# A change to a kernel

A Trainium2 kernel in Tile. Each change is traced through the code before it is run; then its result is given, and at the end why.

## The kernel

This version passes the check below. Parts that the changes do not touch are left out, as marked.

~~~python
import math
from contextlib import ExitStack
import concourse.bass as bass
import concourse.tile as tile
from concourse import mybir
from concourse._compat import with_exitstack
F32 = mybir.dt.float32
BF16 = mybir.dt.bfloat16
U32 = mybir.dt.uint32
I32 = mybir.dt.int32
AF = mybir.ActivationFunctionType
ALU = mybir.AluOpType
AX = mybir.AxisListType
ET = mybir.EngineType
P = 128
PSUM = bass.MemoryType.PSUM
DRAM = bass.MemoryType.DRAM
NPAIR = 28
RING = 16
META = 12
IN_RANGE = "worked out on the chip from counts that add up to the number of tokens"
def pair_path(ne=8):
    pairs = [(a, b) for a in range(ne) for b in range(a + 1, ne)]
    path, used = [(0, 1)], {(0, 1)}
    def go():
        if len(path) == len(pairs):
            return True
        for p in pairs:
            if p not in used and set(p) & set(path[-1]):
                path.append(p)
                used.add(p)
                if go():
                    return True
                path.pop()
                used.discard(p)
        return False
    assert go()
    return path
@with_exitstack
def kernel_body(
    ctx: ExitStack,
    tc: tile.TileContext,
    x: bass.AP,
    w_el: bass.AP,
    b_el: bass.AP,
    w_le: bass.AP,
    b_le: bass.AP,
    router_t: bass.AP,
    expert_w: bass.AP,
    basis: bass.AP,
    golay_t: bass.AP,
    square: bass.AP,
    orders: bass.AP,
    rows: bass.AP,
    out: bass.AP,
):
    nc = tc.nc
    E = x.shape[-1]
    H = E // 2
    L = w_el.shape[1]
    NE = expert_w.shape[0]
    KC = E // P
    TPT = 4
    BLK = TPT * P
    xf = x.rearrange("b s e -> (b s) e")
    of = out.rearrange("b s e -> (b s) e")
    N = xf.shape[0]
    NT = N // P
    NB = N // BLK
    EPS = 1e-5
    X = L + NE
    W2 = H + X
# ... lines 73 to 89 stand in the diff
    ord_sb = const.tile([NPAIR, 3 * NPAIR], F32, name="ord_sb")
    row_sb = const.tile([P, rows.shape[0]], F32, name="row_sb")
    base_r = row_sb[:, 0:NPAIR]
    dbase_r = row_sb[:, NPAIR : 2 * NPAIR]
    mem_r = row_sb[:, 2 * NPAIR : (2 + NE) * NPAIR].rearrange("p (e k) -> p e k", e=NE)
    cnt_r = row_sb[:, (2 + NE) * NPAIR :]
    iota_e = const.tile([P, NE], F32, name="iota_e")
    cum = const.tile([P, NPAIR], BF16, name="cum")
    tok = const.tile([P, NT], I32, name="tok")
    w_sb = const.tile([P, NE, KC, E], F32, name="w_sb")
    def rsqrt_of(pool, var, n: int, name: str):
        v = pool.tile([P, n], F32, name=f"{name}_v")
        nc.vector.tensor_scalar(v, var, EPS, None, ALU.add)
        y = pool.tile([P, n], F32, name=f"{name}_y")
        nc.vector.tensor_scalar(
            y.bitcast(I32), v.bitcast(I32), -0.5, 1597463007.0, ALU.mult, ALU.add
        )
        t = pool.tile([P, n], F32, name=f"{name}_t")
        for _ in range(3):
            nc.vector.tensor_mul(t, y, y)
            nc.vector.scalar_tensor_tensor(t, t, -0.5, v, ALU.mult, ALU.mult)
            nc.vector.scalar_tensor_tensor(y, t, 1.5, y, ALU.add, ALU.mult)
        return y
    def stats(pool, src, n: int, name: str):
        st = pool.tile([P, n, 6], F32, name=f"{name}_st")
        mv = pool.tile([P, n, 2], F32, name=f"{name}_mv")
        for j in range(n):
# ... lines 117 to 126 stand in the diff
            out=xt, in_=xf[b * BLK : (b + 1) * BLK, :].rearrange("(p j) e -> p j e", p=P)
        )
        return xt
    def setup():
        with tc.tile_pool(name="setup", bufs=1) as sp, tc.tile_pool(
            name="setup_ps", bufs=2, space=PSUM
        ) as ps:
            head = w_sb[:, NE - 1, 0:2, :]
            nc.sync.dma_start(
                out=head.rearrange("p t e -> p (t e)"),
                in_=xf[0:2, :].rearrange("(o t) e -> o (t e)", o=1).to_broadcast([P, 2 * E]),
# ... lines 138 to 140 left out
            nc.sync.dma_start(out=ident, in_=square[0])
            wel = sp.tile([P, KC, L], F32, name="wel")
            nc.sync.dma_start(out=wel, in_=w_el.rearrange("(c p) l -> p c l", p=P))
            rt = sp.tile([P, KC, NE], F32, name="rt")
            nc.sync.dma_start(out=rt, in_=router_t.rearrange("(c p) n -> p c n", p=P))
            nc.sync.dma_start(
                out=negb, in_=b_el.rearrange("(o l) -> o l", o=1).to_broadcast([P, L])
            )
            wl = sp.tile([96, E], F32, name="wl")
            nc.gpsimd.memset(wl, 0.0)
            for k in range(3):
                nc.sync.dma_start(out=wl[32 * k : 32 * k + L, :], in_=w_le)
                nc.sync.dma_start(
                    out=wl[32 * k + L : 32 * k + L + 1, :],
                    in_=b_le.rearrange("(o e) -> o e", o=1),
                )
            ht = sp.tile([L, 12], F32, name="ht")
            nc.sync.dma_start(out=ht, in_=golay_t)
            tri = sp.tile([P, P], F32, name="tri")
            nc.sync.dma_start(out=tri, in_=square[1])
            nc.sync.dma_start(out=ord_sb, in_=orders)
            nc.sync.dma_start(
                out=row_sb,
                in_=rows.rearrange("(o n) -> o n", o=1).to_broadcast([P, rows.shape[0]]),
            )
            mv, r = stats(sp, head, 2, "hd")
# ... lines 167 to 173 left out
            scales = (2, 4, 8, 16, 32)
            cnt = sp.tile([P, len(scales)], F32, name="cnt")
# ... lines 176 to 191 left out
            den = n * sum(v * v for v in lx) - sum(lx) ** 2
# ... lines 193 to 211 left out
            nc.gpsimd.iota(
                ki, pattern=[[1, 2], [2 * P, KC // 2]], base=0, channel_multiplier=2
# ... lines 214 to 244 left out
            for h in range(2):
                for i in range(2):
                    pc = ps.tile([P, H], F32, name="pc")
# ... lines 248 to 255 left out
                    nc.scalar.copy(cpm[:, 2 * h + i, 0:H], pc)
                for i in range(2):
                    pw = ps.tile([P, L], F32, name="pw")
                    for c in range(2):
                        nc.tensor.matmul(
                            pw,
                            cpm[:, 2 * h + c, i * P : (i + 1) * P],
# ... lines 263 to 266 left out
                    nc.scalar.copy(cpm[:, 2 * h + i, H : H + L], pw)
            wh = sp.tile([96, E], F32, name="wh")
            nc.vector.tensor_add(wh[:, 0:H], wl[:, 0:H], wl[:, H:E])
            nc.vector.tensor_sub(wh[:, H:E], wl[:, 0:H], wl[:, H:E])
            nc.vector.tensor_scalar(wh, wh, 0.5, None, ALU.mult)
            term = sp.tile([96, E], BF16, name="term")
            nc.vector.tensor_copy(term, wh)
            nc.vector.tensor_copy(wle3[0:32, :], term[0:32, :])
            for k in (1, 2):
                nc.vector.tensor_sub(wh, wh, term)
                nc.vector.tensor_copy(term, wh)
                nc.vector.tensor_copy(
                    wle3[32 * k : 32 * k + 32, :], term[32 * k : 32 * k + 32, :]
                )
            nc.vector.tensor_scalar(negb, negb, -1.0, None, ALU.mult)
            nc.vector.tensor_copy(ht_b, ht)
            nc.vector.tensor_copy(ident_b, ident)
            nc.vector.tensor_copy(tri_b, tri)
            nc.vector.memset(ones_b, 1.0)
            nc.vector.memset(cum, 0.0)
            for e in range(NE):
                nc.vector.memset(iota_e[:, e : e + 1], float(e))
            zero = sp.tile([P, 512], I32, name="zero")
            nc.gpsimd.memset(zero, 0)
            nl = NPAIR * N // P // 512
            nc.gpsimd.dma_start(
                out=lists.rearrange("(p a n) o -> p a (n o)", p=P, a=nl),
# ... lines 294 to 637 stand in the diff
            slot, code_i, 4, RING - 1, ALU.logical_shift_right, ALU.bitwise_and
# ... lines 639 to 648 stand in the diff
    aring = rings.tile([P, RING, E], F32, name="aring")
    wring = rings.tile([P, RING * 16], F32, name="wring")
    nc.vector.memset(wring, 0.0)
    class Tile:
        pass
    tiles = {}
    def gather(dst, src, idx, limit):
        nc.gpsimd.indirect_dma_start(
            out=dst,
            out_offset=None,
            in_=src,
            in_offset=bass.IndirectOffsetOnAxis(ap=idx, axis=0),
# ... lines 661 to 663 left out
    def fetch_tok(t: int):
        k = tiles[t] = Tile()
        k.tok = mp.tile([P, 1], I32, name="tok2")
        gather(k.tok, lists, addr[:, t : t + 1], NPAIR * N)
    def fetch_x(t: int):
        k = tiles[t]
        k.x = xgp.tile([P, E], F32, name="xg")
        gather(k.x, xf, k.tok, N)
        k.rec = mp.tile([P, META], F32, name="rec")
        gather(k.rec, recd, k.tok, N)
    def fetch_y(t: int):
        k = tiles[t]
        k.y = w2.tile([P, E], F32, name="yg", bufs=3)
        gather(k.y, yd, k.tok, N)
    def normalize(t: int):
        k = tiles[t]
        k.xn = w2.tile([P, E], F32, name="xn2")
        nc.vector.tensor_scalar(
            k.xn, k.x, k.rec[:, 10:11], k.rec[:, 11:12], ALU.subtract, ALU.mult
        )
    def turn(t: int):
        k = tiles[t]
        k.pt = ps_x.tile([P, KC * P], F32, name="pt2")
        for c in range(KC):
            nc.tensor.transpose(
                k.pt[:, c * P : (c + 1) * P], k.xn[:, c * P : (c + 1) * P], ident
# ... lines 690 to 698 left out
    def load_regs(i: int):
        for key, src, eng, top in (
            ("w", woff, ET.PE, NE - 1),
            ("a", slot, ET.Activation, RING - 1),
            ("d", slot, ET.DVE, RING - 1),
            ("c", wcol, ET.DVE, RING * 16 - 1),
        ):
            _, vals = nc.values_load_multi_w_load_instructions(
# ... lines 707 to 722 left out
    def product(i: int):
        xw = xws.pop(i)
        pe = ps_e.tile([P, E], F32, name="pe")
        e = regs.pop(("w", i))
        for c in range(KC):
            nc.tensor.matmul(
                pe.unsqueeze(1),
                xw[:, c, :],
                w_sb[:, bass.ds(e, 1), c, :],
                start=(c == 0),
                stop=(c == KC - 1),
            )
        acc = aring[:, bass.ds(regs.pop(("d", i)), 1), :]
        nc.vector.scalar_tensor_tensor(
            acc, pe.unsqueeze(1), wring[:, bass.ds(regs.pop(("c", i)), 1)], acc,
            ALU.mult, ALU.add,
        )
    def gate(t: int):
        acc = aring[:, t % RING, :]
        nc.scalar.activation(acc, acc, AF.Silu, bias=tiles[t].rec[:, 9:10])
    def combine(t: int):
        k = tiles[t]
        k.o = w2.tile([P, E], F32, name="o", bufs=3)
        nc.vector.tensor_add(k.o[:, 0:H], k.y[:, 0:H], k.y[:, H:E])
        nc.vector.tensor_sub(k.o[:, H:E], k.y[:, 0:H], k.y[:, H:E])
        nc.vector.tensor_mul(k.o, k.o, aring[:, t % RING, :])
        nc.vector.tensor_add(k.o, k.o, k.x)
    def put(t: int):
        k = tiles.pop(t)
        dma = nc.gpsimd.indirect_dma_start(
            out=of,
            out_offset=bass.IndirectOffsetOnAxis(ap=k.tok, axis=0),
            in_=k.o,
            in_offset=None,
            bounds_check=N - 1,
            oob_is_err=False,
        )
        tc.declare_no_dep(dma.ins, group="rows", reason="rows of their own")
        tc.add_to_no_dep_group("rows", dma.ins)
    LAST = NPAIR // 2
    AHEAD_R, AHEAD_X, AHEAD_N, AHEAD_T, TAKES = 8, 5, 3, 2, 3
# ... lines 764 to 771 stand in the diff
            if t < AHEAD_T:
                turn(t)
                enter(t)
        open_tile(0)
        for i in range(TAKES):
            take(i)
        for i in range(NI + 2 * LAST):
            t = i // 2
            f = t - LAST
            if i % 4 == 0 and i + 4 < NIP:
                load_regs(i + 4)
            if i % 2 == 0:
                if t + AHEAD_R < NT:
                    fetch_tok(t + AHEAD_R)
                if t + AHEAD_X < NT:
                    fetch_x(t + AHEAD_X)
                if 0 <= f + 2 < NT:
                    fetch_y(f + 2)
                if 0 <= f - 1 < NT:
                    put(f - 1)
                if t + AHEAD_N < NT:
                    normalize(t + AHEAD_N)
                if t + AHEAD_T < NT:
                    turn(t + AHEAD_T)
            elif t + 1 < NT:
# ... lines 797 to 799 left out
            if i % 2 == 0 and t + AHEAD_T < NT:
# ... lines 801 to 803 left out
            if i % 2 == 1 and 0 <= f < NT:
# ... lines 805 to 814 left out
):
# ... lines 816 to 818 left out
    E = L0_attn_x.shape[-1]
    N = L0_attn_x.shape[0] * L0_attn_x.shape[1]
    NE = L0_ffn_expert_weights.shape[0]
# ... lines 822 to 835 left out
    rank = [path.index(p) for p in pairs]
    before = np.array([[float(rj < rk) for rk in rank] for rj in rank])
# ... lines 838 to 840 left out
    base = np.arange(NPAIR) * float(N)
# ... lines 842 to 861 left out
        nc.dram_tensor(n, a.shape, mybir.dt.from_np(a.dtype), kind="ExternalInput").ap()
# ... lines 863 to 869 left out
~~~

## The check

Each version is built for the chip and then run in the instruction-level simulator with its race detector on. The run must end, and the outputs must be finite and agree with the reference within bounds. A version can fail by a data race, a semaphore race, a deadlock, NaN or inf, wrong values, a read of memory that it has not written, or a refusal by the build. The simulator fills memory that was never written with NaN and refuses most reads of bytes that still belong to an earlier tile. Tile gives a tile its slot at its first write; tiles of one tag take their slots in the order in which the code first writes them, while other ready work may be reordered; a deadlock over slots is found when the kernel is built.

## Change 1, to the kernel above

~~~diff
--- before.py
+++ after.py
@@ -73,17 +73,12 @@
     NI = 2 * NT + NPAIR - 1
     NIP = (NI + 3) // 4 * 4
     const = ctx.enter_context(tc.tile_pool(name="const", bufs=1))
+    bt = ctx.enter_context(tc.tile_pool(name="bt", bufs=1))
     dram = ctx.enter_context(tc.tile_pool(name="dram", bufs=1, space=DRAM))
     lists = dram.tile([NPAIR * N, 1], I32, name="lists")
     recd = dram.tile([N, META], F32, name="recd")
     yd = dram.tile([N, E], F32, name="yd")
-    p1 = ExitStack()
-    p1c = p1.enter_context(tc.tile_pool(name="p1c", bufs=1))
     ident = const.tile([P, P], F32, name="ident")
-    cpm = p1c.tile([P, KC, W2], F32, name="cpm")
-    negb = p1c.tile([P, L], F32, name="negb")
-    wle3 = p1c.tile([96, E], BF16, name="wle3")
-    ht_b = p1c.tile([L, 12], BF16, name="ht_b")
     ident_b = const.tile([P, P], BF16, name="ident_b")
     tri_b = const.tile([P, P], BF16, name="tri_b")
     ones_b = const.tile([P, P], BF16, name="ones_b")
@@ -117,10 +112,15 @@
             nc.vector.bn_stats(st[:, j, :], src[:, j, :])
             nc.vector.bn_aggr(mv[:, j, :], st[:, j, :])
         return mv, rsqrt_of(pool, mv[:, :, 1], n, name)
-    xin = p1.enter_context(tc.tile_pool(name="xin", bufs=3))
-    work = p1.enter_context(tc.tile_pool(name="work", bufs=2))
+    p1 = ExitStack()
+    xin = p1.enter_context(tc.tile_pool(name="xin", bufs=4))
     small = p1.enter_context(tc.tile_pool(name="small", bufs=3))
-    keep = p1.enter_context(tc.tile_pool(name="keep", bufs=1))
+    mid = p1.enter_context(tc.tile_pool(name="mid", bufs=1))
+    p1c = p1.enter_context(tc.tile_pool(name="p1c", bufs=1))
+    cpm = p1c.tile([P, KC, W2], F32, name="cpm")
+    negb = p1c.tile([P, L], F32, name="negb")
+    wle3 = p1c.tile([96, E], BF16, name="wle3")
+    ht_b = p1c.tile([L, 12], BF16, name="ht_b")
     def load_block(b: int):
         xt = xin.tile([P, TPT, E], F32, name="xt")
         nc.sync.dma_start(
@@ -294,344 +294,418 @@
                 in_=zero.unsqueeze(1).to_broadcast([P, nl, 512]),
             )
             nc.gpsimd.iota(tok, pattern=[[BLK, NB], [1, TPT]], base=0, channel_multiplier=TPT)
+    GT = 2 * TPT
+    NG = NT // GT
+    AHEAD_S, AHEAD_L, LATE = 11, 14, 13
+    rounds = [(t, 2 * GT) for t in range(0, NT - 2 * GT, 2 * GT)]
+    rounds += [(NT - 2 * GT, GT), (NT - GT, GT)]
     xts = {}
-    xts[0] = load_block(0)
+    for b in range(2):
+        xts[b] = load_block(b)
     setup()
-    xts[1] = load_block(1)
+    for b in range(2, 4):
+        xts[b] = load_block(b)
+    work = p1.enter_context(tc.tile_pool(name="work", bufs=2))
     ps_t = p1.enter_context(tc.tile_pool(name="ps_t", bufs=2, space=PSUM))
+    ps_e = p1.enter_context(tc.tile_pool(name="ps_e", bufs=1, space=PSUM))
+    ps_r = p1.enter_context(tc.tile_pool(name="ps_r", bufs=1, space=PSUM))
+    ps_g = p1.enter_context(tc.tile_pool(name="ps_g", bufs=2, space=PSUM))
     ps_y = p1.enter_context(tc.tile_pool(name="ps_y", bufs=2, space=PSUM))
-    ps_g = p1.enter_context(tc.tile_pool(name="ps_g", bufs=1, space=PSUM))
-    ps_w = p1.enter_context(tc.tile_pool(name="ps_w", bufs=1, space=PSUM))
-    cor3s = [keep.tile([P, TPT, 3, 32], BF16, name=f"cor3_{i}") for i in range(2)]
+    cor3s = [p1c.tile([P, GT, 3, 32], BF16, name=f"cor3_{i}") for i in range(2)]
     for c3 in cor3s:
         nc.vector.memset(c3, 0.0)
         nc.vector.memset(c3[:, :, :, L : L + 1], 1.0)
-    recs = [keep.tile([P, 2 * TPT, META], F32, name=f"rec{i}") for i in range(3)]
+    recs = [p1c.tile([P, 2 * GT, META], F32, name=f"rec{i}") for i in range(4)]
     for r in recs:
         nc.vector.memset(r, 0.0)
-    class Block:
+    rev = p1c.tile([P, NE], F32, name="rev")
+    nc.vector.tensor_scalar(rev, iota_e, -1.0, float(NE), ALU.mult, ALU.add)
+    base_b = p1c.tile([1, NPAIR], BF16, name="base_b")
+    nc.vector.tensor_copy(base_b, base_r[0:1, :])
+    class Group:
         pass
-    blocks = {}
-    def norm(b: int):
-        k = blocks[b] = Block()
-        xt = xts.pop(b)
-        rec = recs[(b // 2) % 3]
-        half = slice((b % 2) * TPT, (b % 2 + 1) * TPT)
-        mv, r = stats(small, xt, TPT, "ln")
-        nmr = small.tile([P, TPT], F32, name="nmr")
-        nc.vector.scalar_tensor_tensor(nmr, mv[:, :, 0], -1.0, r, ALU.mult, ALU.mult)
-        nc.vector.tensor_copy(rec[:, half, 10], mv[:, :, 0])
-        nc.vector.tensor_copy(rec[:, half, 11], r)
-        xn = work.tile([P, TPT, E], F32, name="xn")
-        for j in range(TPT):
-            nc.scalar.activation(
-                xn[:, j, :], xt[:, j, :], AF.Identity,
-                bias=nmr[:, j : j + 1], scale=r[:, j : j + 1],
-            )
-        k.pm = work.tile([P, TPT, E], F32, name="pm")
-        nc.gpsimd.tensor_tensor(k.pm[:, :, 0:H], xn[:, :, 0:H], xn[:, :, H:E], ALU.add)
-        nc.gpsimd.tensor_tensor(k.pm[:, :, H:E], xn[:, :, 0:H], xn[:, :, H:E], ALU.subtract)
-        k.ym = work.tile([P, TPT, 2, W2], F32, name="ym")
-        k.yo = work.tile([P, TPT, E], F32, name="yo")
-        k.pmt = {}
+    groups = [Group() for _ in range(NG)]
+    for s in range(NG):
+        groups[s].rec = recs[(s // 2) % 4][:, (s % 2) * GT : (s % 2 + 1) * GT, :]
+    xns, pts, pmts, pys, yos, exs = {}, {}, {}, {}, {}, {}
+    def bn(g: int):
+        k, j = groups[g // GT], g % GT
+        if j == 0:
+            k.st = small.tile([P, GT, 6], F32, name="st")
+            k.mv = small.tile([P, GT, 2], F32, name="mv")
+        nc.vector.bn_stats(k.st[:, j, :], xts[g // TPT][:, g % TPT, :])
+        nc.vector.bn_aggr(k.mv[:, j, :], k.st[:, j, :])
+    def scale(s: int):
+        k = groups[s]
+        v = small.tile([P, GT], F32, name="v")
+        y = small.tile([P, GT], F32, name="y")
+        t = small.tile([P, GT], F32, name="t")
+        r = k.rec[:, :, 11]
+        ops = [
+            lambda: nc.vector.tensor_scalar(v, k.mv[:, :, 1], EPS, None, ALU.add),
+            lambda: nc.vector.tensor_scalar(
+                y.bitcast(I32), v.bitcast(I32), -0.5, 1597463007.0, ALU.mult, ALU.add
+            ),
+        ]
+        for n in range(3):
+            ops += [
+                lambda: nc.vector.tensor_mul(t, y, y),
+                lambda: nc.vector.scalar_tensor_tensor(t, t, -0.5, v, ALU.mult, ALU.mult),
+                lambda to=(r if n == 2 else y): nc.vector.scalar_tensor_tensor(
+                    to, t, 1.5, y, ALU.add, ALU.mult
+                ),
+            ]
+        ops.append(lambda: nc.vector.tensor_copy(k.rec[:, :, 10], k.mv[:, :, 0]))
+        k.nmr = small.tile([P, GT], F32, name="nmr")
+        ops.append(
+            lambda: nc.vector.scalar_tensor_tensor(
+                k.nmr, k.mv[:, :, 0], -1.0, r, ALU.mult, ALU.mult
+            )
+        )
+        return ops
+    def norm(g: int):
+        k, j = groups[g // GT], g % GT
+        xns[g] = work.tile([P, E], F32, name="xn", bufs=3)
+        nc.scalar.activation(
+            xns[g], xts[g // TPT][:, g % TPT, :], AF.Identity,
+            bias=k.nmr[:, j : j + 1], scale=k.rec[:, j, 11:12],
+        )
     def transpose(g: int):
-        k, j = blocks[g // TPT], g % TPT
-        pt = ps_t.tile([P, KC, P], F32, name="pt")
+        xn = xns.pop(g)
+        pts[g] = ps_t.tile([P, KC, P], F32, name="pt")
         for c in range(KC):
-            nc.tensor.transpose(pt[:, c, :], k.pm[:, j, c * P : (c + 1) * P], ident)
-        k.pmt[j] = work.tile([P, KC, P], F32, name="pmt", bufs=3)
-        nc.scalar.copy(k.pmt[j], pt)
+            nc.tensor.transpose(pts[g][:, c, :], xn[:, c * P : (c + 1) * P], ident)
+    def fold(g: int):
+        pt = pts.pop(g)
+        pmts[g] = work.tile([P, KC, P], F32, name="pmt", bufs=LATE + 4)
+        u, v = pt[:, 0:2, :], pmts[g][:, 2:4, :]
+        nc.scalar.copy(v, pt[:, 2:4, :])
+        nc.vector.tensor_tensor(pmts[g][:, 0:2, :], u, v, ALU.add)
+        nc.vector.tensor_tensor(v, u, v, ALU.subtract)
+    def latents(g: int):
+        k, j = groups[g // GT], g % GT
+        if j == 0:
+            k.pex = ps_e.tile([P, GT, X], F32, name="pex")
+        for c in range(KC):
+            nc.tensor.matmul(
+                k.pex[:, j, :], pmts[g][:, c, :], cpm[:, c, H:W2],
+                start=(c == 0), stop=(c == KC - 1),
+            )
+    def code(s: int):
+        k = groups[s]
+        def take_ex():
+            for n, (t, size) in enumerate(rounds):
+                if t <= s * GT < t + size:
+                    if s * GT == t:
+                        exs[n] = work.tile([P, size, X], F32, name="ex")
+                    k.ex = exs[n][:, s * GT - t : (s + 1) * GT - t, :]
+            nc.scalar.copy(k.ex, k.pex)
+        def bits():
+            k.bits = small.tile([P, GT, L], BF16, name="bits")
+            nc.vector.tensor_tensor(
+                k.bits, k.ex[:, :, 0:L], negb.unsqueeze(1).to_broadcast([P, GT, L]), ALU.is_gt
+            )
+        def turn_bits():
+            k.bt = small.tile([L, GT, P], BF16, name="bt", bufs=2)
+            for h in range(0, GT, TPT):
+                pg = ps_g.tile([L, TPT, P], F32, name="pg")
+                for j in range(TPT):
+                    nc.tensor.matmul(
+                        pg[:, j, :], k.bits[:, h + j, :], ident_b, start=True, stop=True
+                    )
+                nc.scalar.copy(k.bt[:, h : h + TPT, :], pg)
+        def syndrome():
+            k.pg = ps_g.tile([P, GT, 12], F32, name="pg")
+            for j in range(GT):
+                nc.tensor.matmul(k.pg[:, j, :], k.bt[:, j, :], ht_b, start=True, stop=True)
+        def correct():
+            syn = small.tile([P, GT, 12], F32, name="syn")
+            nc.vector.tensor_scalar(syn, k.pg, 0.5, None, ALU.is_gt)
+            w = small.tile([P, GT], F32, name="w")
+            nc.vector.tensor_reduce(w, syn, AX.X, ALU.add)
+            fix = small.tile([P, GT, 12], BF16, name="fix")
+            nc.vector.scalar_tensor_tensor(
+                fix, w.unsqueeze(2).to_broadcast([P, GT, 12]), 3.5, syn, ALU.is_le, ALU.mult
+            )
+            k.c3 = cor3s[s % 2]
+            nc.vector.tensor_copy(
+                k.c3[:, :, :, 12:L],
+                k.bits[:, :, 12:L].unsqueeze(2).to_broadcast([P, GT, 3, L - 12]),
+            )
+            nc.vector.tensor_tensor(
+                k.c3[:, :, :, 0:12],
+                k.bits[:, :, 0:12].unsqueeze(2).to_broadcast([P, GT, 3, 12]),
+                fix.unsqueeze(2).to_broadcast([P, GT, 3, 12]),
+                ALU.not_equal,
+            )
+        def turn_word():
+            k.ct = small.tile([96, GT, P], BF16, name="ct", bufs=2)
+            for h in range(0, GT, TPT):
+                pg = ps_g.tile([96, TPT, P], F32, name="pg")
+                for j in range(TPT):
+                    nc.tensor.matmul(
+                        pg[:, j, :], k.c3[:, h + j, :, :].rearrange("p k l -> p (k l)"),
+                        ident_b, start=True, stop=True,
+                    )
+                nc.scalar.copy(k.ct[:, h : h + TPT, :], pg)
+        return [take_ex, bits, turn_bits, syndrome, correct, turn_word]
     def filt(g: int):
-        k, j = blocks[g // TPT], g % TPT
-        py = ps_y.tile([P, 2, 512], F32, name="py")
+        k, j = groups[g // GT], g % GT
+        pmt = pmts.pop(g)
+        py = pys[g] = ps_y.tile([P, E], F32, name="py")
+        nc.tensor.matmul(py, k.ct[:, j, :], wle3, start=True, stop=False)
         for h in range(2):
             for c in range(2):
                 nc.tensor.matmul(
-                    py[:, h, 0:W2],
-                    k.pmt[j][:, 2 * h + c, :],
-                    cpm[:, 2 * h + c, :],
-                    start=(c == 0),
-                    stop=(c == 1),
+                    py[:, h * H : (h + 1) * H],
+                    pmt[:, 2 * h + c, :],
+                    cpm[:, 2 * h + c, 0:H],
+                    start=False,
+                    stop=(h == 1 and c == 1),
                 )
-        nc.scalar.copy(k.ym[:, j, :, :], py[:, :, 0:W2])
-    sups = {}
-    def extras(b: int):
-        if b % 2 == 0:
-            sups[b // 2] = work.tile([P, 2 * TPT, X], F32, name="ex")
-        k = blocks[b]
-        k.ex = sups[b // 2][:, (b % 2) * TPT : (b % 2 + 1) * TPT, :]
-        nc.vector.tensor_add(k.ex, k.ym[:, :, 0, H:W2], k.ym[:, :, 1, H:W2])
-        k.bits = small.tile([P, TPT, L], BF16, name="bits")
-        nc.vector.tensor_tensor(
-            k.bits, k.ex[:, :, 0:L], negb.unsqueeze(1).to_broadcast([P, TPT, L]), ALU.is_gt
-        )
-    def code_a(b: int):
-        k = blocks[b]
-        pg = ps_g.tile([L, TPT, P], F32, name="pg")
-        for j in range(TPT):
-            nc.tensor.matmul(pg[:, j, :], k.bits[:, j, :], ident_b, start=True, stop=True)
-        k.bt = small.tile([L, TPT, P], BF16, name="bt")
-        nc.scalar.copy(k.bt, pg)
-    def code_b(b: int):
-        k = blocks[b]
-        pg = ps_g.tile([P, TPT, 12], F32, name="pg")
-        for j in range(TPT):
-            nc.tensor.matmul(pg[:, j, :], k.bt[:, j, :], ht_b, start=True, stop=True)
-        syn = small.tile([P, TPT, 12], F32, name="syn")
-        nc.vector.tensor_scalar(syn, pg, 0.5, None, ALU.is_gt)
-        w = small.tile([P, TPT], F32, name="w")
-        nc.vector.tensor_reduce(w, syn, AX.X, ALU.add)
-        fix = small.tile([P, TPT, 12], BF16, name="fix")
-        nc.vector.scalar_tensor_tensor(
-            fix, w.unsqueeze(2).to_broadcast([P, TPT, 12]), 3.5, syn, ALU.is_le, ALU.mult
-        )
-        k.c3 = cor3s[b % 2]
-        nc.vector.tensor_tensor(
-            k.c3[:, :, :, 0:12],
-            k.bits[:, :, 0:12].unsqueeze(2).to_broadcast([P, TPT, 3, 12]),
-            fix.unsqueeze(2).to_broadcast([P, TPT, 3, 12]),
-            ALU.not_equal,
-        )
-        nc.vector.tensor_copy(
-            k.c3[:, :, :, 12:L],
-            k.bits[:, :, 12:L].unsqueeze(2).to_broadcast([P, TPT, 3, L - 12]),
-        )
-    def code_c(b: int):
-        k = blocks[b]
-        pg = ps_g.tile([96, TPT, P], F32, name="pg")
-        for j in range(TPT):
-            nc.tensor.matmul(
-                pg[:, j, :], k.c3[:, j, :, :].rearrange("p k l -> p (k l)"), ident_b,
-                start=True, stop=True,
-            )
-        k.ct = small.tile([96, TPT, P], BF16, name="ct")
-        nc.scalar.copy(k.ct, pg)
-    def code_d(b: int, j: int):
-        k = blocks[b]
-        pw = ps_w.tile([P, E], F32, name="pw")
-        nc.tensor.matmul(pw, k.ct[:, j, :], wle3, start=True, stop=True)
-        nc.vector.tensor_add(
-            k.yo[:, j, :].rearrange("p (h n) -> p h n", h=2),
-            pw.rearrange("p (h n) -> p h n", h=2),
-            k.ym[:, j, :, 0:H],
-        )
-    def store(b: int):
-        nc.sync.dma_start(
-            out=yd[b * BLK : (b + 1) * BLK, :].rearrange("(p j) e -> p j e", p=P),
-            in_=blocks[b].yo,
-        )
-    S = 2 * TPT
-    def route_a(s: int):
-        ex = sups[s]
-        rec = recs[s % 3]
-        lg = ex[:, :, L:X]
-        mx = small.tile([P, S], F32, name="mx")
-        nc.vector.tensor_reduce(mx, lg, AX.X, ALU.max)
-        pb = small.tile([P, S, NE], F32, name="pb")
-        nc.vector.tensor_tensor(pb, lg, mx.unsqueeze(2).to_broadcast([P, S, NE]), ALU.subtract)
-        nc.scalar.activation(pb, pb, AF.Exp)
-        sm = small.tile([P, S], F32, name="sm")
-        nc.vector.tensor_reduce(sm, pb, AX.X, ALU.add)
-        nc.vector.reciprocal(sm, sm)
-        nc.vector.tensor_mul(pb, pb, sm.unsqueeze(2).to_broadcast([P, S, NE]))
-        top = small.tile([P, S, 8], F32, name="top")
-        idx = small.tile([P, S, 8], U32, name="idx")
-        for j in range(S):
-            nc.vector.max(top[:, j, :], pb[:, j, :])
-            nc.vector.max_index(idx[:, j, :], top[:, j, :], pb[:, j, :])
-        idf = small.tile([P, S, 2], F32, name="idf")
-        nc.vector.tensor_copy(idf, idx[:, :, 0:2])
-        den = small.tile([P, S], F32, name="den")
-        nc.vector.tensor_reduce(den, top[:, :, 0:2], AX.X, ALU.add)
-        nc.vector.tensor_scalar(den, den, 1e-6, None, ALU.add)
-        nc.vector.reciprocal(den, den)
-        wt = small.tile([P, S, 2], F32, name="wt")
-        nc.vector.tensor_mul(wt, top[:, :, 0:2], den.unsqueeze(2).to_broadcast([P, S, 2]))
-        pw = small.tile([P, S, 2], F32, name="pw")
-        nc.vector.tensor_mul(pw, top[:, :, 0:2], wt)
-        nc.vector.tensor_reduce(rec[:, :, 9], pw, AX.X, ALU.add)
-        io = iota_e.unsqueeze(1).to_broadcast([P, S, NE])
-        hot = small.tile([P, 2, S, NE], F32, name="hot")
-        wtd = small.tile([P, 2, S, NE], F32, name="wtd")
-        for n in range(2):
-            nc.vector.tensor_tensor(
-                hot[:, n], io, idf[:, :, n : n + 1].to_broadcast([P, S, NE]), ALU.is_equal
-            )
-            nc.vector.tensor_mul(
-                wtd[:, n], hot[:, n], wt[:, :, n : n + 1].to_broadcast([P, S, NE])
-            )
-        nc.vector.tensor_add(rec[:, :, 0:NE], wtd[:, 0], wtd[:, 1])
-        sel = small.tile([P, S, NE], F32, name="sel")
-        nc.vector.tensor_add(sel, hot[:, 0], hot[:, 1])
-        oh = small.tile([P, S, NPAIR], BF16, name="oh")
+    def evict(g: int):
+        b, j = g // TPT, g % TPT
+        if j == 0:
+            yos[b] = work.tile([P, TPT, E], F32, name="yo")
+        nc.scalar.copy(yos[b][:, j, :], pys.pop(g))
+        if j == TPT - 1:
+            nc.sync.dma_start(
+                out=yd[b * BLK : (b + 1) * BLK, :].rearrange("(p j) e -> p j e", p=P),
+                in_=yos.pop(b),
+            )
+    def route(n: int):
+        t0, S = rounds[n]
+        SN = [P, S, NE]
+        st = Group()
+        def new(name, shape, dt=F32):
+            full = [P, {S: 2 * GT}.get(shape[1], shape[1])] + list(shape[2:])
+            made = small.tile(full, dt, name=name, bufs=2 if name == "dst" else 1)
+            return made[:, 0 : shape[1]]
+        def wide(a):
+            return a.unsqueeze(2).to_broadcast(SN)
+        rv = rev.unsqueeze(1).to_broadcast(SN)
+        v = nc.vector
+        def begin():
+            st.ex = exs.pop(n)
+            st.rec = recs[(t0 // (2 * GT)) % 4][:, t0 % (2 * GT) : t0 % (2 * GT) + S, :]
+            st.mx = new("mx", [P, S])
+            v.tensor_reduce(st.mx, st.ex[:, :, L:X], AX.X, ALU.max)
+        def shift():
+            st.pb = new("pb", SN)
+            v.tensor_tensor(st.pb, st.ex[:, :, L:X], wide(st.mx), ALU.subtract)
+            nc.scalar.activation(st.pb, st.pb, AF.Exp)
+        def total():
+            st.sm = new("sm", [P, S])
+            v.tensor_reduce(st.sm, st.pb, AX.X, ALU.add)
+        ops = [
+            begin,
+            shift,
+            None,
+            total,
+            lambda: v.reciprocal(st.sm, st.sm),
+            lambda: v.tensor_mul(st.pb, st.pb, wide(st.sm)),
+        ]
+        def largest(src, hot):
+            def a():
+                st.m = new("m", [P, S])
+                v.tensor_reduce(st.m, getattr(st, src), AX.X, ALU.max)
+            def b():
+                st.eq = new("eq", SN)
+                v.tensor_tensor(st.eq, getattr(st, src), wide(st.m), ALU.is_equal)
+            def d():
+                st.at = new("at", [P, S])
+                v.tensor_reduce(st.at, st.eq, AX.X, ALU.max)
+            def e():
+                setattr(st, hot, new(hot, SN))
+                v.tensor_tensor(getattr(st, hot), rv, wide(st.at), ALU.is_equal)
+            return [a, b, lambda: v.tensor_mul(st.eq, st.eq, rv), d, e]
+        def rest():
+            st.pr = new("pr", SN)
+            v.scalar_tensor_tensor(st.pr, st.hot1, -2.0, st.pb, ALU.mult, ALU.add)
+        ops += largest("pb", "hot1") + [rest] + largest("pr", "hot2")
+        def chosen():
+            st.sel = new("sel", SN, BF16)
+            v.tensor_add(st.sel, st.hot1, st.hot2)
+        def probs():
+            st.sp = new("sp", SN)
+            v.tensor_mul(st.sp, st.pb, st.sel)
+        def norm_of():
+            st.den = new("den", [P, S])
+            v.tensor_reduce(st.den, st.sp, AX.X, ALU.add)
+        ops += [
+            chosen,
+            probs,
+            norm_of,
+            lambda: v.tensor_scalar(st.den, st.den, 1e-6, None, ALU.add),
+            lambda: v.reciprocal(st.den, st.den),
+        ]
+        def pair(d, at):
+            if d == 1:
+                st.oh = new("oh", [P, S, NPAIR], BF16)
+            v.tensor_mul(
+                st.oh[:, :, at : at + NE - d], st.sel[:, :, 0 : NE - d], st.sel[:, :, d:NE]
+            )
         at = 0
         for d in range(1, NE):
-            nc.vector.tensor_mul(
-                oh[:, :, at : at + NE - d], sel[:, :, 0 : NE - d], sel[:, :, d:NE]
-            )
+            ops.append(lambda d=d, at=at: pair(d, at))
             at += NE - d
-        nc.sync.dma_start(
-            out=recd[s * S * P : (s + 1) * S * P, :].rearrange(
-                "(h p j) m -> p h j m", h=2, p=P
-            ),
-            in_=rec.rearrange("p (h j) m -> p h j m", h=2),
-        )
-        return oh
-    def route_b(s: int, oh):
-        pr = ps_g.tile([P, S, NPAIR], F32, name="pg")
-        nc.tensor.matmul(
-            pr.rearrange("p s k -> p (s k)"), tri_b, oh.rearrange("p s k -> p (s k)"),
-            start=True, stop=False,
-        )
-        for i in range(S - 1):
+        A = S // 4
+        def quads():
+            st.q4 = small.tile([P, 4, NPAIR], BF16, name="q4", bufs=1)[:, 0:A]
+            with nc.allow_low_precision("counts up to 4"):
+                v.tensor_reduce(
+                    st.q4, st.oh.rearrange("p (a b) k -> p a k b", b=4), AX.X, ALU.add
+                )
+        def rank():
+            pr = st.pk = ps_r.tile([P, 2 * GT, NPAIR], F32, name="pk")[:, 0:S, :]
             nc.tensor.matmul(
-                pr[:, i + 1 :, :],
-                ones_b,
-                oh[:, i, :].unsqueeze(1).to_broadcast([P, S - 1 - i, NPAIR]),
-                start=False,
-                stop=False,
-            )
-        nc.tensor.matmul(
-            pr, ones_b, cum.unsqueeze(1).to_broadcast([P, S, NPAIR]), start=False, stop=True
-        )
-        place = small.tile([P, S, NPAIR], F32, name="place")
-        nc.vector.tensor_tensor(
-            place, pr, base_r.unsqueeze(1).to_broadcast([P, S, NPAIR]), ALU.add
-        )
-        nc.vector.tensor_mul(place, place, oh)
-        dst = small.tile([P, S], I32, name="dst")
-        dstf = small.tile([P, S], F32, name="dstf")
-        nc.vector.tensor_reduce(dstf, place, AX.X, ALU.add)
-        nc.vector.tensor_copy(dst, dstf)
-        more = small.tile([P, NPAIR], F32, name="more")
-        nc.vector.tensor_reduce(more, oh.rearrange("p s k -> p k s"), AX.X, ALU.add)
-        nc.vector.tensor_add(cum, cum, more)
-        for j in range(S):
+                pr.rearrange("p s k -> p (s k)"), tri_b, st.oh.rearrange("p s k -> p (s k)"),
+                start=True, stop=False,
+            )
+            p4 = pr.rearrange("p (a b) k -> p a b k", b=4)
+            o4 = st.oh.rearrange("p (a b) k -> p a b k", b=4)
+            for a in range(A - 1):
+                nc.tensor.matmul(
+                    pr[:, 4 * (a + 1) :, :],
+                    ones_b,
+                    st.q4[:, a, :].unsqueeze(1).to_broadcast([P, S - 4 * (a + 1), NPAIR]),
+                    start=False, stop=False,
+                )
+            for b in range(3):
+                nc.tensor.matmul(
+                    p4[:, :, b + 1 :, :],
+                    ones_b,
+                    o4[:, :, b : b + 1, :].to_broadcast([P, A, 3 - b, NPAIR]),
+                    start=False, stop=False,
+                )
+            nc.tensor.matmul(
+                pr, ones_b[0:1, :], base_b.unsqueeze(1).to_broadcast([1, S, NPAIR]),
+                start=False, stop=False,
+            )
+            nc.tensor.matmul(
+                pr, ones_b, cum.unsqueeze(1).to_broadcast([P, S, NPAIR]),
+                start=False, stop=True,
+            )
+        def place():
+            st.pl = new("pl", [P, S, NPAIR])
+            v.tensor_mul(st.pl, st.pk, st.oh)
+        def where():
+            st.dst = new("dst", [P, S], I32)
+            with nc.allow_low_precision("whole numbers"):
+                v.tensor_reduce(st.dst, st.pl, AX.X, ALU.add)
+        def scatter(j):
             dma = nc.gpsimd.indirect_dma_start(
                 out=lists,
-                out_offset=bass.IndirectOffsetOnAxis(ap=dst[:, j : j + 1], axis=0),
-                in_=tok[:, s * S + j : s * S + j + 1],
+                out_offset=bass.IndirectOffsetOnAxis(ap=st.dst[:, j : j + 1], axis=0),
+                in_=tok[:, t0 + j : t0 + j + 1],
                 in_offset=None,
                 bounds_check=NPAIR * N - 1,
                 oob_is_err=False,
             )
             tc.declare_no_dep(dma.ins, group="lists", reason="rows of their own")
             tc.add_to_no_dep_group("lists", dma.ins)
+        def more():
+            st.mo = small.tile([P, NPAIR], F32, name="mo", bufs=1)
+            v.tensor_reduce(st.mo, st.q4.rearrange("p a k -> p k a"), AX.X, ALU.add)
+        weights = [
+            lambda: v.tensor_mul(st.rec[:, :, 0:NE], st.sp, wide(st.den)),
+            lambda: v.tensor_mul(st.sp, st.sp, st.rec[:, :, 0:NE]),
+            lambda: v.tensor_reduce(st.rec[:, :, 9], st.sp, AX.X, ALU.add),
+            lambda: nc.sync.dma_start(
+                out=recd[t0 * P : (t0 + S) * P, :].rearrange(
+                    "(h p j) m -> p h j m", h=S // TPT, p=P
+                ),
+                in_=st.rec.rearrange("p (h j) m -> p h j m", h=S // TPT),
+            ),
+        ]
+        ops += [quads, rank]
+        ops += weights if n + 1 < len(rounds) else []
+        ops += [None, place, where]
+        ops += [lambda j=j: scatter(j) for j in range(S)]
+        ops += [more, lambda: v.tensor_add(cum, cum, st.mo)]
+        ops += weights if n + 1 == len(rounds) else []
+        return ops
     def load_expert(e: int):
         nc.sync.dma_start(
             out=w_sb[:, e, :, :], in_=expert_w[e].rearrange("(c p) o -> p c o", p=P)
         )
-    norm(0)
-    transpose(0)
-    ohs = {}
-    for b in range(NB + 2):
-        if b + 2 < NB:
-            xts[b + 2] = load_block(b + 2)
-        if 1 <= b <= NE:
-            load_expert(b - 1)
-        if b + 1 < NB:
-            norm(b + 1)
-        for j in range(TPT):
-            g = b * TPT + j
-            if g + 1 < NT:
-                transpose(g + 1)
-            if g < NT:
-                filt(g)
-            if 1 <= b <= NB:
-                c = b - 1
-                (
-                    lambda: extras(c),
-                    lambda: code_a(c),
-                    lambda: code_b(c),
-                    lambda: code_c(c),
-                )[j]()
-            if 2 <= b <= NB + 1:
-                code_d(b - 2, j)
-        if 2 <= b:
-            store(b - 2)
-        if 1 <= b <= NB and (b - 1) % 2 == 1:
-            s = (b - 1) // 2
-            ohs[s] = route_a(s)
-            route_b(s, ohs.pop(s))
-    p1.close()
-    bt = ctx.enter_context(tc.tile_pool(name="bt", bufs=1))
     addr = bt.tile([P, NT], I32, name="addr")
     code_i = bt.tile([1, NIP], I32, name="code_i")
     woff = bt.tile([1, NIP], I32, name="woff")
     slot = bt.tile([1, NIP], I32, name="slot")
     wcol = bt.tile([1, NIP], I32, name="wcol")
-    with tc.tile_pool(name="mid", bufs=2) as mid, tc.tile_pool(
-        name="mid_ps", bufs=1, space=PSUM
-    ) as ps:
-        pc = ps.tile([NPAIR, P], F32, name="pc")
+    ti = mid.tile([P, 2], I32, name="ti")
+    nc.gpsimd.iota(ti, pattern=[[P, 2]], base=0, channel_multiplier=P)
+    tf = mid.tile([P, 2], F32, name="tf")
+    nc.vector.tensor_copy(tf, ti)
+    qi = mid.tile([P, NT], I32, name="qi")
+    nc.gpsimd.iota(qi, pattern=[[P, NT]], base=0, channel_multiplier=1)
+    qf = mid.tile([P, NT], F32, name="qf")
+    nc.vector.tensor_copy(qf, qi)
+    tv = mid.tile([P, 1], BF16, name="tv")
+    nc.vector.tensor_scalar(tv, tf[:, 0:1], 16.0 / P, -16.0 * (NT - 1), ALU.mult, ALU.add)
+    ev = mid.tile([P, NE], BF16, name="ev")
+    nc.vector.tensor_scalar(ev, iota_e, -float(NE), None, ALU.add)
+    md = Group()
+    def bounds_a():
+        pc = ps_g.tile([NPAIR, P], F32, name="pg")
         nc.tensor.matmul(pc, cum, ones_b, start=True, stop=True)
-        cntk = mid.tile([NPAIR, P], F32, name="cntk", bufs=1)
-        nc.vector.tensor_copy(cntk, pc)
-        po = ps.tile([P, 3 * NPAIR], F32, name="po")
-        nc.tensor.matmul(po, cntk, ord_sb, start=True, stop=True)
-        off = mid.tile([P, 3 * NPAIR], F32, name="off", bufs=1)
-        nc.vector.tensor_copy(off, po)
-        begin, end = off[:, 0:NPAIR], off[:, NPAIR : 2 * NPAIR]
-        step = mid.tile([P, NPAIR], F32, name="step", bufs=1)
-        nc.vector.tensor_sub(step, dbase_r, off[:, 2 * NPAIR :])
-        qi = mid.tile([P, NT], I32, name="qi", bufs=1)
-        nc.gpsimd.iota(qi, pattern=[[P, NT]], base=0, channel_multiplier=1)
-        qf = mid.tile([P, NT], F32, name="qf", bufs=1)
-        nc.vector.tensor_copy(qf, qi)
-        G = 16
-        for t in range(0, NT, G):
-            cmp = mid.tile([P, G, NPAIR], F32, name="cmp")
-            nc.vector.tensor_tensor(
-                cmp,
-                qf[:, t : t + G].unsqueeze(2).to_broadcast([P, G, NPAIR]),
-                begin.unsqueeze(1).to_broadcast([P, G, NPAIR]),
-                ALU.is_ge,
-            )
-            nc.vector.tensor_mul(
-                cmp, cmp, step.unsqueeze(1).to_broadcast([P, G, NPAIR])
-            )
-            jump = mid.tile([P, G], F32, name="jump")
-            nc.vector.tensor_reduce(jump, cmp, AX.X, ALU.add)
-            nc.vector.tensor_add(addr[:, t : t + G], jump, qf[:, t : t + G])
-        ti = mid.tile([P, 2], I32, name="ti", bufs=1)
-        nc.gpsimd.iota(ti, pattern=[[P, 2]], base=0, channel_multiplier=P)
-        tf = mid.tile([P, 2], F32, name="tf", bufs=1)
-        nc.vector.tensor_copy(tf, ti)
-        lo = mid.tile([P, NPAIR], F32, name="lo", bufs=1)
+        md.cnt = mid.tile([NPAIR, P], F32, name="cntk")
+        nc.vector.tensor_copy(md.cnt, pc)
+    def bounds_b():
+        po = ps_g.tile([P, 3 * NPAIR], F32, name="pg")
+        nc.tensor.matmul(po, md.cnt, ord_sb, start=True, stop=True)
+        md.off = mid.tile([P, 3 * NPAIR], F32, name="off")
+        nc.vector.tensor_copy(md.off, po)
+        md.step = mid.tile([P, NPAIR], F32, name="step")
+        nc.vector.tensor_sub(md.step, dbase_r, md.off[:, 2 * NPAIR :])
+    G = 16
+    def place_q(t: int):
+        begin = md.off[:, 0:NPAIR]
+        cmp = mid.tile([P, G, NPAIR], F32, name="cmp", bufs=2)
+        nc.vector.tensor_tensor(
+            cmp,
+            qf[:, t : t + G].unsqueeze(2).to_broadcast([P, G, NPAIR]),
+            begin.unsqueeze(1).to_broadcast([P, G, NPAIR]),
+            ALU.is_ge,
+        )
+        nc.vector.tensor_mul(cmp, cmp, md.step.unsqueeze(1).to_broadcast([P, G, NPAIR]))
+        jump = mid.tile([P, G], F32, name="jump", bufs=2)
+        nc.vector.tensor_reduce(jump, cmp, AX.X, ALU.add)
+        nc.vector.tensor_add(addr[:, t : t + G], jump, qf[:, t : t + G])
+    def takes_a():
+        begin, end = md.off[:, 0:NPAIR], md.off[:, NPAIR : 2 * NPAIR]
+        lo = mid.tile([P, NPAIR], F32, name="lo")
         nc.vector.tensor_scalar(lo, begin, tf[:, 0:1], None, ALU.max)
-        hi = mid.tile([P, NPAIR], F32, name="hi", bufs=1)
+        hi = mid.tile([P, NPAIR], F32, name="hi")
         nc.vector.tensor_scalar(hi, end, tf[:, 1:2], None, ALU.min)
         nc.vector.tensor_tensor(lo, lo, hi, ALU.is_lt)
-        use = mid.tile([P, NE, NPAIR], F32, name="use", bufs=1)
+        use = mid.tile([P, NE, NPAIR], F32, name="use")
         nc.vector.tensor_mul(use, mem_r, lo.unsqueeze(1).to_broadcast([P, NE, NPAIR]))
-        takes = mid.tile([P, NE], F32, name="takes", bufs=1)
-        nc.vector.tensor_reduce(takes, use, AX.X, ALU.max)
-        takes_b = mid.tile([P, NE], BF16, name="takes_b", bufs=1)
-        nc.vector.tensor_copy(takes_b, takes)
-        pn = ps.tile([P, NE], F32, name="pn")
-        nc.tensor.matmul(pn, tri_b, takes_b, start=True, stop=True)
-        first = mid.tile([P, 1], F32, name="first", bufs=1)
-        nc.vector.tensor_reduce(first, pn, AX.X, ALU.add)
-        num = mid.tile([P, NE], F32, name="num", bufs=1)
+        md.takes = mid.tile([P, NE], F32, name="takes")
+        nc.vector.tensor_reduce(md.takes, use, AX.X, ALU.max)
+        takes_b = mid.tile([P, NE], BF16, name="takes_b")
+        nc.vector.tensor_copy(takes_b, md.takes)
+        md.pn = ps_g.tile([P, NE], F32, name="pg")
+        nc.tensor.matmul(md.pn, tri_b, takes_b, start=True, stop=True)
+    def takes_b():
+        first = mid.tile([P, 1], F32, name="first")
+        nc.vector.tensor_reduce(first, md.pn, AX.X, ALU.add)
+        md.num = mid.tile([P, NE], F32, name="num")
         run = first
         for e in range(NE):
-            nc.vector.tensor_add(num[:, e : e + 1], run, takes[:, e : e + 1])
-            run = num[:, e : e + 1]
-        nc.vector.tensor_mul(num, num, takes)
-        tv = mid.tile([P, 1], BF16, name="tv", bufs=1)
-        nc.vector.tensor_scalar(
-            tv, tf[:, 0:1], 16.0 / P, -16.0 * (NT - 1), ALU.mult, ALU.add
-        )
-        ev = mid.tile([P, NE], BF16, name="ev", bufs=1)
-        nc.vector.tensor_scalar(ev, iota_e, -float(NE), None, ALU.add)
-        pi = ps.tile([1, NIP], F32, name="pi")
-        for e in range(NE):
-            hot = mid.tile([P, NIP], BF16, name="hot")
-            nc.vector.tensor_scalar(hot, cnt_r[:, 0:NIP], num[:, e : e + 1], None, ALU.is_equal)
-            nc.tensor.matmul(pi, tv, hot, start=(e == 0), stop=False)
-            nc.tensor.matmul(pi, ev[:, e : e + 1], hot, start=False, stop=(e == NE - 1))
-        codef = mid.tile([1, NIP], F32, name="codef", bufs=1)
-        nc.vector.tensor_scalar(codef, pi, 16.0 * (NT - 1) + NE, None, ALU.add)
+            nc.vector.tensor_add(md.num[:, e : e + 1], run, md.takes[:, e : e + 1])
+            run = md.num[:, e : e + 1]
+        nc.vector.tensor_mul(md.num, md.num, md.takes)
+        md.pi = ps_g.tile([1, NIP], F32, name="pg")
+    def takes_c(e: int):
+        hot = mid.tile([P, NIP], BF16, name="hot", bufs=2)
+        nc.vector.tensor_scalar(hot, cnt_r[:, 0:NIP], md.num[:, e : e + 1], None, ALU.is_equal)
+        nc.tensor.matmul(md.pi, tv, hot, start=(e == 0), stop=False)
+        nc.tensor.matmul(md.pi, ev[:, e : e + 1], hot, start=False, stop=(e == NE - 1))
+    def takes_d():
+        codef = mid.tile([1, NIP], F32, name="codef")
+        nc.vector.tensor_scalar(codef, md.pi, 16.0 * (NT - 1) + NE, None, ALU.add)
         nc.vector.tensor_copy(code_i, codef)
         nc.vector.tensor_scalar(wcol, code_i, 16 * RING - 1, None, ALU.bitwise_and)
         nc.vector.tensor_scalar(
@@ -639,10 +713,104 @@
         )
         nc.vector.tensor_scalar(woff, code_i, 15, None, ALU.bitwise_and)
         nc.vector.tensor_scalar(woff, woff, float(NE - 1), None, ALU.min)
+    def pass_1():
+        codes, routes, scales = {}, [], []
+        def push(n):
+            done = 0
+            while routes and done < n:
+                op = routes.pop(0)
+                if op is None:
+                    return
+                op()
+                done += 1
+        for g in range(-AHEAD_S, NT):
+            if (g + AHEAD_L) % TPT == 0 and 4 <= (g + AHEAD_L) // TPT < NB:
+                xts[(g + AHEAD_L) // TPT] = load_block((g + AHEAD_L) // TPT)
+            if g >= 0 and g % TPT == 2 and g // TPT < NE:
+                load_expert(g // TPT)
+            if 0 <= g + 1 < NT:
+                transpose(g + 1)
+            if g + AHEAD_S < NT:
+                bn(g + AHEAD_S)
+                if (g + AHEAD_S) % GT == GT - 1:
+                    scales += scale((g + AHEAD_S) // GT)
+            if 0 <= g + 2 < NT:
+                norm(g + 2)
+            if 0 <= g + 1 < NT:
+                fold(g + 1)
+            for _ in range(13):
+                if scales:
+                    scales.pop(0)()
+            if g < 0:
+                continue
+            if g % GT == 0 and g:
+                codes[g] = code(g // GT - 1)
+            for n, (t, size) in enumerate(rounds):
+                if g == t + size:
+                    routes += [None] + route(n)
+            k = codes.get(g // GT * GT)
+            if k and g % GT == 0:
+                k[0]()
+                k[1]()
+            elif k and g % GT <= 4:
+                k[g % GT + 1]()
+            push(4 if g < NT - GT else 7)
+            if g >= LATE:
+                filt(g - LATE)
+                evict(g - LATE)
+            latents(g)
+        g = NT - LATE
+        late = code(NG - 1)
+        late[0]()
+        late[1]()
+        routes += route(len(rounds) - 1)
+        filt(g)
+        late[2]()
+        push(99)
+        evict(g)
+        push(8)
+        filt(g + 1)
+        evict(g + 1)
+        late[3]()
+        filt(g + 2)
+        evict(g + 2)
+        late[4]()
+        push(99)
+        filt(g + 3)
+        evict(g + 3)
+        filt(g + 4)
+        evict(g + 4)
+        late[5]()
+        push(99)
+        g += 5
+        for n, piece in enumerate(
+            (
+                bounds_a,
+                bounds_b,
+                lambda: (place_q(0), takes_a()),
+                takes_b,
+                lambda: [takes_c(e) for e in range(NE)],
+                takes_d,
+            )
+        ):
+            piece()
+            if n < 8 and g < NT:
+                filt(g)
+                evict(g)
+                g += 1
+        while g < NT:
+            filt(g)
+            evict(g)
+            g += 1
+        for t in range(G, NT, G):
+            place_q(t)
+    with tc.manual_schedule():
+        pass_1()
+    p1.close()
+    xgp = ctx.enter_context(tc.tile_pool(name="xgp", bufs=21))
+    mp = ctx.enter_context(tc.tile_pool(name="mp", bufs=27))
+    w2 = ctx.enter_context(tc.tile_pool(name="w2", bufs=2))
     rings = ctx.enter_context(tc.tile_pool(name="rings", bufs=1))
-    xgp = ctx.enter_context(tc.tile_pool(name="xgp", bufs=21))
-    w2 = ctx.enter_context(tc.tile_pool(name="w2", bufs=2))
-    mp = ctx.enter_context(tc.tile_pool(name="mp", bufs=27))
     ps_x = ctx.enter_context(tc.tile_pool(name="ps_x", bufs=2, space=PSUM))
     ps_e = ctx.enter_context(tc.tile_pool(name="ps_e", bufs=5, space=PSUM))
     xring = rings.tile([P, RING, KC * P], F32, name="xring")
@@ -764,8 +932,8 @@
     with tc.manual_schedule():
         for t in range(AHEAD_R):
             fetch_tok(t)
-        for t in range(AHEAD_X):
-            fetch_x(t)
+            if 2 <= t and t - 2 < AHEAD_X:
+                fetch_x(t - 2)
         load_regs(0)
         for t in range(AHEAD_N):
             normalize(t)
~~~

### Trace

1. The diff, hunk by hunk.
- Hunk 1: `bt` opens before `dram`; `p1`, `p1c` and its four tiles move down.
- Hunk 2: `xin` goes from 3 to 4 bufs; `mid` joins `p1`; `keep` goes.
- Hunk 3: pass 1 becomes per-tile steps. PSUM pools: `ps_t` 2, `ps_e` 1, `ps_r` 1, `ps_g` 2, `ps_y` 2. `cor3s` widen to `GT`; four `recs`; new `rev`, `base_b`; routing in rounds; the middle phase uses tag `pg`.
- Hunk 4: `pass_1` under `manual_schedule`; `p1.close()` after it.
- Hunk 5: `fetch_x(t - 2)` interleaved with `fetch_tok(t)`.

2. Sizes. The shapes are left out. The halves `pt[:, 0:2]` and `pt[:, 2:4]` give KC=4, E=512, H=256. L=24 (Golay), NE=8, X=32, W2=288. `tf` holds one tile per partition, so NT≤128, and `G = 16` divides NT. For NT=128: rounds of 16 at 0..96, then (112,8), (120,8).

3. PSUM banks. `pt` is 2048 B, `pex` 8×32×4=1024 B, `pk` 16×28×4=1792 B, the largest `pg` 2048 B, `py` 2048 B. Total 2+1+1+2+2=8 banks. `setup_ps` has closed before these open. It fits exactly.

4. SBUF per partition. `const`: `w_sb` 64 KiB plus about 4. `xin` 32. `work`: `xn` 6, `pmt` 17×2=34, `ex` 4, `yo` 16, so 60. `p1c`: `cpm` 4.5, `wle3` 1, `cor3` 3, `recs` 3, about 12. `small`: `bt` 4, `ct` 4, `syn`/`bits`/`fix` 3, route tiles about 8, about 21. `mid` about 11, `bt` pool about 5. Sum near 145+64=209 by these round figures, against about 208 usable, so bytes follow.

5. Bytes, NT=128, NIP=284.
- `const`: 65536+512+768+336+`row_sb` (280+≥284)×4=2256+32+64+512 = 70016.
- `bt`: 512+4×1136=5056. `xin` 32768.
- `work`: 6144+34816+4096+16384=61440.
- `p1c`: 4608+96+1024+32+3072+3072+96=12000.
- `small`: `st` 576, `mv` 192, `v,y,t,nmr,w` 480, `bits` 1152, `bt`+`ct` 8192, `syn` 1152, `fix` 576, five [P,16] tiles 320, six [P,16,8] f32 3072, `sel` 256, `oh` 896, `q4` 224, `pl` 1792, `dst` 128, `mo` 128 = 19136.
- `mid`: `qi`,`qf` 1024, `cntk` 512, `off` 352, `step`,`lo`,`hi` 384, `cmp` 3584, `jump` 128, `use` 896, `hot` 1152, `codef` 1152, small ones 256 = 9440.
Total at least 209856 B = 204.9 KiB, under about 208 KiB by at most about 3 KiB. Step 4 rounded up. The margin rests on the unseen length of `rows` and on padding; the printed lines show a fit.

6. `xin` slots. Block b≥4 loads at g=4b−14, into the slot of block b−4, whose last reader `norm(4b−13)` runs at g=4b−15. One trip earlier, so no cycle. `bn(4b)` runs at g=4b−11, after the load. Block 4: load at 2, `norm(3)` at 1, `bn(16)` at 5.

7. Scale before norm. Group s finishes `bn` at g=8s−4; `scale` queues 2+9+1+1=13 ops and the 13-trip loop drains them in that trip. `norm(8s)` comes at g=8s−2. `transpose(g+1)` pops an `xn` made one trip before; `fold(g+1)` follows.

8. `fold`. ScalarE copies `pt[:, 2:4]` to `v`; VectorE forms u+v and u−v with one PSUM input each, which is legal. ScalarE and VectorE share the bank, but the add reads `v`, so it waits for the copy. Chunks 0:2 and 2:4 are features 0:H and H:E, matching the old `pm`.

9. `pmt` lifetime. `fold(g+1)` to `filt(g−13)`: 15 live tiles against 17 bufs.

10. `pex`. Each j starts a group in one bank; `start` clears bits, not data, per the Trainium skill, PSUM, and each group of four completes before the next opens. The four-chunk sum equals the old sum of both halves. `take_ex` at g=8(s+1) precedes `latents(g)` in that trip, which frees the single slot.

11. Code timing. Stages run at offsets 0,0,1,2,3,4; `ct` of group s exists at g=8s+12; `filt(8s)` runs at 8s+13. Its last reader is at 8s+20, two bufs. `k.pg` is made at offset 2 and read at offset 3 with no other `pg` between. In `filt`, the first matmul writes all 512 columns with `start=True`, setting every bit, so the four later ones accumulate.

12. Routes. A 16-round has 6+11+5+7+2+4+3+16+2=56 entries with two `None`, plus the leading one. Trips of 4: [None],[2 ops],[4]×8 for 32 ops (total..weights: 3+11+5+7+2+4=32), [None], then 20 ops in 5 trips: 16 trips, equal to the spacing. `route` is queued before `take_ex` in the trip, and `begin` runs a trip later. Ops stay in queue order, so bufs=1 tags have no later reader. `cum` is read by `rank` after the previous add. `recs` reuse is four rounds on.

13. Tail. Round (112,8) starts at g=120: 48 entries after the lead. Pushes of 7: None; 2; five trips cover 32 ops, the fifth ending on None; g=127 does 7 of 12. Five remain. Then the last route is appended. `push(99)`: 5 plus `begin`, `shift`, stop. `push(8)`: 8 ops. `push(99)`: through `rank`, stop. Last `push(99)`: `place` to weights, empty. So `cum` is final before `bounds_a`. `filt(115..119)` use group 14; `late[5]` precedes `filt(120)`. Smaller NT shifts all of this equally.

14. `pg` in the middle phase. Each tile is read before the second following allocation: `pn` is read in `takes_b` before `pi` is first written.

15. Routing values. `at` = max(eq·rev) picks the lowest index; `pr` = pb−2·hot1 removes it. Weights and `rec[:,:,9]` match. `base_b` holds k·N, k≤27, exact in bf16 when N is a power of two or a small multiple. `q4`≤4; `cum` per partition ≤NT, exact. Rank = partitions before + earlier quads + earlier in quad + base + cum, as before.

16. New operand forms. The `p4[:, :, b+1:, :]` output has three free dims, one bank, bits set by the first matmul; `o4` broadcasts with step 0. Both low-precision reduces (bf16 `q4`, int32 `dst`) sit inside `allow_low_precision`. The Trainium skill does not say how many dims a matmul operand takes. The K=1 matmul writes the bank in the same accumulation chain; the skill warns of different row tiles in one bank, and this one starts at partition 0 like its neighbours, so its rows overlap theirs.

17. Expert loads. Expert 7 loads at g=30 over `head`, last read in `setup`, earlier in program order. Hunk 5: `fetch_x(0..4)` at t=2..6, each after its `fetch_tok`.

18. Weighing. No certain fault was found. The riskiest access is `filt` reading `k.ct` in the tail, closed by `late[5]()` before `g += 5`. Remaining risks: the SBUF margin of at most about 3 KiB and the new matmul forms, both build refusals. The forecast is a pass.

Verdict before the run: it passes the check (chance of passing: 62 in 100).

### Result

The version failed with a data race.

~~~text
RaceCondition: Single-core race (core 0)
WRITE(out) without proper synchronization with prior op WRITE(out) that updates DMASW5_49 to 1504, but this WRITE only waited on DMASW5_49 >= 1488. Both are SDMA packets (numbered per (queue, engine) ring, over the whole run, in the order their producers registered them): prior is packets on SWDGE queue 0 (qPoolDynamic) engines 0,1,2,3,4,5,6,7,8,9,10,11,12,13,14,15 (#749 on engine 0); current is packets on SWDGE queue 0 (qPoolDynamic) engines 0,1,2,3,4,5,6,7,8,9,10,11,12,13,14,15 (#751 on engine 0): the two DMAs spray these bytes over their engines differently (or the simulator does not know w [cut]
Prior Instruction I-14784 :  PL DMACopy wait:S[DVE_49]>=2449 out=[dt.float32@out_set:[[512, 16384], [1, 512]]] in=[dt.float32@o_14773_set:[[512, 128], [1, 512]], dt.int32@tok2_13455_set:[[1, 128], [1, 1]], R[Pool_val_16383_14782]] queue=qPoolDynamic mode=Copy oob_is_err=False cce_op=AluOpType.bypass single_packet=False ant_dge_precooked=False  update:S[DMASW5_49]+=16
Current Instruction I-14849 :  PL DMACopy wait:S[DVE_49]>=2455 out=[dt.float32@out_set:[[512, 16384], [1, 512]]] in=[dt.float32@o_14802_set:[[512, 128], [1, 512]], dt.int32@tok2_13506_set:[[1, 128], [1, 1]], R[Pool_val_16383_14847]] queue=qPoolDynamic mode=Copy oob_is_err=False cce_op=AluOpType.bypass single_packet=False ant_dge_precooked=False  update:S[DMASW7_49]+=16
~~~

## Trying a fix

Two `put` scatters write the same rows of `out`: the later waits for `DMASW5_49` 1488, not the earlier one's 1504. `declare_no_dep` permits that only if every token is listed once. At g=120, 29 entries of round (96,16) are still queued. Pushes of 7 clear them by g=124, so g=127 leaves 31 entries of (112,8). The tail's `push(99)`, `push(8)`, `push(99)` run 18, 8 and 4 of those, then `begin` and `shift` of (120,8). The last `push(99)` returns at the `None` after `rank`. Its `place`, `where`, eight scatters, `cum` addition and `weights` never run. So 1024 tokens are unlisted, and the last eight tiles read zeros, token 0. The change's `push` tail causes this. The queue must be empty before `bounds_a` reads `cum`; draining there holds for any backlog.

~~~diff
--- before.py
+++ after.py
@@ -782,5 +782,6 @@
         evict(g + 4)
         late[5]()
-        push(99)
+        while routes:
+            push(99)
         g += 5
         for n, piece in enumerate(
~~~

The loop's first call stops after `rank`; its second runs the 15 remaining entries, so all 16384 tokens are scattered, `cum` is final and `recd` complete before `bounds_a`. Rows then are distinct in every `put`. No tile or byte is added beyond what the last round was meant to use, and `pk` and `dst` keep their queue order. What remains is a value or ordering fault that the duplicate rows hid, which looks unlikely. Chance of passing: 88 in 100.

The patched version passed the check.

The pass confirms that draining `routes` before `bounds_a` cures the fault: the loop emits only ops that the change meant to run. It shows nothing of a chip, where the patched version was not run. The forecast's "15 remaining entries" should be 16: `place`, `where`, eight scatters, two `cum` ops and four `weights`.

## Why change 1 failed

Scatters may be declared free of dependencies on each other only while they write different rows, or while something else orders those that share a row. `declare_no_dep(... "rows of their own")` rests on `lists` naming each token once, and that holds only when every round's scatters are emitted. Before the change `route_b` issued them directly in each call, with no queue to leave unfinished. A chip would be harmed: by the code, 1024 output rows get no write (not run).

The trace in hindsight. Step 13 went wrong: "Round (112,8) starts at g=120 ... Five remain." It assumed an empty queue at g=120. Step 12 had counted "16 trips, equal to the spacing", which holds only between 16-tile rounds; the line `rounds += [(NT - 2 * GT, GT), (NT - GT, GT)]` puts (112,8) only 8 trips after (96,16).

Carried forward, the queue after g=127 holds 18 ops, a `None` and 12 ops, not five. One `None` more than counted stands before the end, and no push follows the last `push(99)`. So "empty" and "`cum` is final before `bounds_a`" are false, and step 18's forecast of a pass falls with them. Step 12's "`begin` runs a trip later" also fails for round (112,8), whose `begin` runs at g=125. Step 17 did not ask whether `put` still had unique rows. The bank total of step 3 holds.

To carry over. When ops are deferred into a Python list drained by counted pushes with stop markers, carry the backlog across every change of round spacing and confirm that the list is empty after the last push. Where a scatter is declared free of dependencies because its rows are unique, check that the code that builds its indices is still emitted in full.
